# A change to a kernel

A Trainium2 kernel in raw Bass. Each change is traced through the code before it is run; then its result is given, and at the end why.

## The inputs

From the reference program:

~~~python
kernel_name = 'mk_cond_seq_d2_seqx_r8_4e9589'
~~~

The reference program's inputs, by name, type and shape:

~~~text
x: float32 [16, 128, 144]
cond_1152: float32 [16, 144]
L0_cond_w_adaln: float32 [144, 864]
L0_cond_b_adaln: float32 [864]
L0_cond_w_qkv: float32 [144, 432]
L0_cond_b_qkv: float32 [432]
L0_cond_w_proj: float32 [144, 144]
L0_cond_b_proj: float32 [144]
L0_cond_w_gate: float32 [144, 4]
L0_cond_w1: float32 [4, 144, 576]
L0_cond_b1: float32 [4, 576]
L0_cond_w2: float32 [4, 576, 144]
L0_cond_b2: float32 [4, 144]
L1_cond_ln1_w: float32 [144]
L1_cond_ln1_b: float32 [144]
L1_cond_wq: float32 [144, 144]
L1_cond_wk: float32 [144, 144]
L1_cond_wv: float32 [144, 144]
L1_cond_wo: float32 [144, 144]
L1_cond_wo_b: float32 [144]
L1_cond_ln2_w: float32 [144]
L1_cond_ln2_b: float32 [144]
L1_cond_fc1_w: float32 [144, 576]
L1_cond_fc1_b: float32 [576]
L1_cond_fc2_w: float32 [576, 144]
L1_cond_fc2_b: float32 [144]
L1_cond_ada_w: float32 [144, 864]
L1_cond_ada_b: float32 [864]
~~~

## The kernel

This version passes the check below. Parts that the changes do not touch are left out, as marked.

~~~python
from contextlib import ExitStack
import concourse.bass as bass
from concourse import mybir
ALU = mybir.AluOpType
ACT = mybir.ActivationFunctionType
AX = mybir.AxisListType
F32 = mybir.dt.float32
F32R = mybir.dt.float32r
BF16 = mybir.dt.bfloat16
P = 128
BATCH, SEQ, C = 16, 128, 144
HEADS, HD = 16, 9
EXPERTS, HID = 4, 576
SCALE = HD ** -0.5
EPS = (1e-6, 1e-5)
CM = P
CR = C - CM
SLOT = 32
NS = P // SLOT
G = 4
NG = BATCH // G
# ... lines 22 to 28 stand in the diff
MROWS = SROWS + 2
CT = HD * HEADS
ROWS8 = 8 * HEADS
VW = 32
MT0 = EXPERTS * HID // P
MT1 = 5
MSET = (0, 1, 3, 4)
def build(nc, x, cond, w_adaln, b_adaln, w_qkv, b_qkv, w_proj, b_proj, w_gate, w1, b1, w2, b2,
          ln1_w, ln1_b, wq, wk, wv, wo, wo_b, ln2_w, ln2_b, fc1_w, fc1_b, fc2_w, fc2_b,
          ada_w, ada_b, out):
    qk_dram = nc.dram_tensor("qk_scratch", [G, 2, PARTS, CT, SEQ], BF16).ap()
    gate_dram = nc.dram_tensor("gate_scratch", [2, 2, BATCH, C], F32).ap()
    with ExitStack() as ctx:
        def sb(name, shape, dt=F32):
            return ctx.enter_context(nc.sbuf_tensor(name, shape, dt))
# ... lines 44 to 51 stand in the diff
        stats = sb("stats", [P, G, 6])
        msum, mdif, sq2, mean, vdif, vown = [sb(n, [P, G]) for n in
# ... lines 54 to 57 left out
        xn = sb("xn", [P, G, CM])
        xr = sb("xr", [P, G, NS, SLOT])
# ... lines 60 to 69 left out
        lnm = sb("lnm", [P, 4])
        lnr = sb("lnr", [P, 4])
        c_nat = sb("c_nat", [BATCH, C + 1])
        c_tmp = sb("c_tmp", [BATCH, 3 * C])
        cT = sb("cT", [P, BATCH])
        cTr = sb("cTr", [CR + 1, BATCH])
        gates = sb("gates", [BATCH, 2, 2 * C])
# ... lines 77 to 83 left out
        wqk_hi = [sb(f"wqk_hi{l}", [P, 2 * C], F32R) for l in range(2)]
        wqk_lo = [sb(f"wqk_lo{l}", [P, 2 * C], F32R) for l in range(2)]
        wqk_r = [sb(f"wqk_r{l}", [P, 2 * C], F32R) for l in range(2)]
        wv_r = [sb(f"wv_r{l}", [P, C], F32R) for l in range(2)]
        wo_m = [sb(f"wo_m{l}", [P, C]) for l in range(2)]
        wo_r = [sb(f"wo_r{l}", [CR + 1, C]) for l in range(2)]
# ... lines 90 to 101 left out
        w2_sb = sb("w2_sb", [P, EXPERTS * MT1, C])
# ... lines 103 to 105 left out
        hid4 = sb("hid4", [P, GT])
        NA = 6 * C
        ada_m = [hid[:, (2 * l) * NA:(2 * l + 1) * NA] for l in range(2)]
        ada_r = [hid[0:CR + 1, (2 * l + 1) * NA:(2 * l + 2) * NA] for l in range(2)]
        o = 4 * NA
        s1 = hid[:, o:o + N0]
        s1r = hid[:, o + N0:o + 2 * N0]
        o += 2 * N0
        sf = hid[:, o:o + N1]
        sfr = hid[:, o + N1:o + 2 * N1]
        parts = sb("parts", [P, 3, PARTS, GT], BF16)
        resid = sb("resid", [P, GT])
        QA = sb("QA", [P, G, HEADS, SEQ], BF16)
        KA = sb("KA", [P, G, HEADS, SEQ], BF16)
        V = sb("V", [P, G, HEADS, VW])
# ... lines 121 to 156 left out
        def need(eng, name, value):
            if isinstance(value, int) and value <= 0:
                return
            eng.wait_ge(s[name], value)
        def xt(t):
            return xs[:, bass.ds(t * C, C)] if not isinstance(t, int) else xs[:, t * C:(t + 1) * C]
        def col(tile, ph, t):
            return tile[:, ph, t:t + 1] if isinstance(t, int) else tile[:, ph, bass.ds(t, 1)]
        def following(ph, g):
# ... lines 166 to 172 stand in the diff
                own = k < G
                if pos + LEAD < QUADS * G or (own and not last):
                    yield "MAX", pos + LEAD
                if own:
                    yield "SCORE", pos
                if not last and pos in (3, 4, 5):
                    yield "QK_PARTS", pos - 3
                if not last and pos in (5, 8, 12):
                    yield "LOAD", (1, (5, 8, 12).index(pos))
                if pos - 1 < QUADS * G and not (first and pos == 0):
                    yield "PV", pos - 1
                if q == 2 and (k + 1 < G or (own and not last)):
# ... lines 185 to 192 stand in the diff
                if pos == 0:
                    yield "V3", 0
# ... lines 195 to 214 stand in the diff
                    yield "QK", t
                    yield "QK_PARTS", t
                for j in range(G):
                    yield "LOAD", (0, j)
# ... lines 219 to 235 stand in the diff
                    yield "LOGITS", 0
                if not (first and m < 4):
                    yield "UP", m
                if L == 0 and m == 6:
                    yield "LOGITS_T", 0
                if L == 0 and m == 10:
                    yield "MIX", 0
# ... lines 243 to 257 left out
        def phases(eng, setup, attention, mlp):
            def group(order, stage, L, g):
                for what, i in order:
                    if what == "MLP":
                        mlp(*i, L, 0)
                    elif what == "START":
                        attention(*i, L + 1, 0, True)
                    else:
                        stage(what, i, L, g)
            setup()
# ... lines 268 to 274 stand in the diff
                group(mlp_order(L, True, False), mlp, L, 0)
                with eng.Fori(1, NG - 1) as g:
                    group(mlp_order(L, False, False), mlp, L, g)
                group(mlp_order(L, False, True), mlp, L, NG - 1)
        def after(ph, g):
            return (ph + 1, 0) if isinstance(g, int) and g == NG - 1 else (ph, g + 1)
        def inputs_used(eng, ph, g):
            if isinstance(g, int) and g == 0:
# ... lines 283 to 287 left out
        def rows(t):
            return P if t < 2 else 2 * HEADS
# ... lines 290 to 296 left out
        def _(sp):
# ... lines 298 to 301 left out
            def load_ada(L, w, b):
                done = s[f"ld_ada{L}"]
                sp.dma_start(ada_m[L], w[0:CM, :]).then_inc(done, 16)
                sp.dma_start(ada_r[L][0:CR, :], w[CM:C, :]).then_inc(done, 16)
                sp.dma_start(ada_r[L][CR:CR + 1, :], b.unsqueeze(0)).then_inc(done, 16)
            load_ada(0, w_adaln, b_adaln)
            sp.dma_start(sq[0][:, :], w_qkv[0:CM, :]).then_inc(s["ld_qkv0"], 16)
            need(sp, "zeroed", 1)
            for k in range(NS):
# ... lines 311 to 329 stand in the diff
                        sp.dma_start(sqr[1][SLOT * k:SLOT * k + CR, i * C:(i + 1) * C],
                                     w[CM:C, :]).then_inc(s["ld_qkv1"], 16)
                e = w1.rearrange("e c h -> c e h")
# ... lines 333 to 340 stand in the diff
                    sp.dma_start(s1r[a:a + CR, :].rearrange("p (e h) -> p e h", e=EXPERTS),
                                 e[CM:C]).then_inc(s["ld_w1"], 16)
                    sp.dma_start(s1r[a + CR:a + CR + 1, :], b1f).then_inc(s["ld_w1"], 16)
                    sp.dma_start(sgr[a:a + CR, :], w_gate[CM:C, :]).then_inc(s["ld_w1"], 16)
                    sp.dma_start(sfr[a:a + CR, :], fc1_w[CM:C, :]).then_inc(s["ld_f1"], 16)
                    sp.dma_start(sfr[a + CR:a + CR + 1, :], fc1_b.unsqueeze(0)).then_inc(s["ld_f1"], 16)
                half = P // 2
                for e in range(EXPERTS):
                    m, odd = MT1 * e, e % 2
                    sp.dma_start(w2_sb[:, m + odd:m + odd + 4, :],
                                 w2[e, odd * half:odd * half + 4 * P, :].rearrange("(m p) c -> p m c", p=P)
                                 ).then_inc(s["ld_w2"], 16)
                    if odd:
                        sp.dma_start(w2_sb[half:P, m, :], w2[e, 0:half, :]).then_inc(s["ld_w2"], 16)
                    else:
                        sp.dma_start(w2_sb[0:half, m + 4, :], w2[e, 4 * P:HID, :]).then_inc(s["ld_w2"], 16)
                sp.dma_start(b2_sb[:, :, :], b2.partition_broadcast(P)).then_inc(s["ld_w2"], 16)
                sp.dma_start(f2_sb[:, 0:4, :],
                             fc2_w[0:4 * P, :].rearrange("(m p) c -> p m c", p=P)).then_inc(s["ld_w2"], 16)
                sp.dma_start(f2_sb[0:HID - 4 * P, 4, :], fc2_w[4 * P:HID, :]).then_inc(s["ld_w2"], 16)
                sp.dma_start(f2_sb[HID - 4 * P:HID - 4 * P + 1, 4, :],
                             fc2_b.unsqueeze(0)).then_inc(s["ld_w2"], 16)
# ... lines 363 to 375 left out
            def load_qk(a, j):
# ... lines 377 to 385 left out
                for p in range(PARTS):
                    r = p * PARTS * HD
                    sp.dma_start(KA[r:r + PARTS * HD, j, :, :].rearrange("p h t -> p (h t)"),
                                 qk_dram[j, 1, p].rearrange("(d h) t -> d (h t)", h=HEADS)
                                 .partition_broadcast(PARTS)).then_inc(qk_ld[j], 16)
            def load_gate(L, which, g, dst, name, done, count):
                need(sp, done, count)
# ... lines 393 to 411 stand in the diff
                if what == "LOAD":
                    load_qk(a + i[0], i[1])
            def mlp(what, i, L, g):
                m = NG * L + g
                if what == "GATE_LOAD":
                    load_gate(L, 1, g, g_mlp, "g_mlp_ld", "x_mlp", G * m)
                if what == "DOWN" and i == G - 1 and L == 1:
                    need(sp, "x_mlp", G * m + G)
                    t = G * g
                    ov = out.rearrange("b p c -> p b c")
                    dst = ov[:, t:t + G, :] if isinstance(g, int) else ov[:, bass.ds(t, G), :]
# ... lines 423 to 429 stand in the diff
            gp = nc.gpsimd
            gp.memset(ident[:, :], 0.0)
            gp.memset(identb[:, :], 0.0)
            gp.memset(xr[:, :, :, :], 0.0)
            gp.memset(minus_half[:, :], -0.5)
            gp.memset(lnr[:, 0:1], 1.0)
            gp.memset(lnr[:, 1:2], 0.0)
            gp.memset(lnr[:, 2:3], 1.0)
            gp.memset(lnr[:, 3:4], 0.0).then_inc(s["pooled"], 1)
            pool.wait_ge(s["pooled"], 1)
            for m in (ident, identb):
                gp.affine_select(out=m[:, :], in_=m[:, :], compare_op=ALU.not_equal, fill=1.0, base=0,
                                 pattern=[[-1, P]], channel_multiplier=1)
            gp.memset(xr[:, :, :, CR:CR + 1], 1.0).then_inc(s["pooled"], 1)
            gp.memset(V[:, :, :, :], 0.0).then_inc(s["pooled"], 1)
            pool.wait_ge(s["pooled"], 3)
# ... lines 446 to 451 stand in the diff
                                 ALU.subtract).then_inc(s["split_s"], 1)
                pool.wait_ge(s["split_s"], 3 * n + 1)
                for i in range(2):
                    a = SLOT * (2 * i + 1)
                    gp.tensor_tensor(rest[a:a + SLOT, :], srcr[a:a + SLOT, :],
                                     rest[a:a + SLOT, :].bitcast(F32),
                                     ALU.subtract).then_inc(s["split_s"], 1)
                    pool.wait_ge(s["split_s"], 3 * n + 2 + i)
            def inverse_deviation(ph, g):
                n = NG * ph + g
                need(pool, "aggr_s", n + 1)
                gp.tensor_tensor(rstd[:, :], var_eps[:, :], minus_half[:, :],
                                 ALU.pow).then_inc(s["rstd_s"], 1)
# ... lines 465 to 469 left out
            def attention(what, i, L, g, start=False):
# ... lines 471 to 483 left out
            def mlp(what, i, L, g):
# ... lines 485 to 490 left out
                for j in range(G):
# ... lines 492 to 494 left out
                    wcol = cw[:, j, :].unsqueeze(2).to_broadcast([P, EXPERTS, C])
                    need(pool, "b2_s", 3 * t - 1)
                    gp.tensor_tensor(bw[:, :, :], b2_sb[:, :, :], wcol, ALU.mult).then_inc(s["b2_s"], 1)
                    need(pool, "b2_s", 3 * t + 1)
                    gp.tensor_tensor(bw2[:, :, :], bw[:, 0:2, :], bw[:, 2:4, :],
                                     ALU.add).then_inc(s["b2_s"], 1)
                    need(pool, "b2_s", 3 * t + 2)
# ... lines 502 to 508 stand in the diff
            def h_main(ph, g):
                n = NG * ph + g
                inputs_used(act, ph, g)
                if isinstance(n, int) and n == 0:
                    act.wait_ge(s["mod_read"], 1)
                need(act, "T_done", 2 * n + 1)
                for j in range(G):
                    t = G * g + j
                    last = sc.activation(h32[:, j * SEQ:(j + 1) * SEQ], PREP[:, j * SEQ:(j + 1) * SEQ],
                                         ACT.Identity, bias=col(b_main, ph, t), scale=col(a_main, ph, t))
                last.then_inc(s["h_main"], 1)
            def h_round(ph, g, rest):
                n = NG * ph + g
                if rest:
                    need(act, "h_rest", n + 1)
                    sc.copy(hR[:, :], r32[:, :]).then_inc(s["r_hi"], 1)
# ... lines 525 to 536 stand in the diff
                sc.copy(parts[0:n, t, 1, :], resid[0:n, :]).then_inc(s["part_b"], 1)
            def v_out(a, k):
                need(act, "v_mm", 2 * a + k + 1)
                if isinstance(a, int) and a == 0 and k == 0:
                    act.wait_ge(s["pooled"], 4)
                if k == 0:
                    need(act, "pv_mm", 16 * (a - 1) + 12)
                    sc.copy(V[:, 0:G - 1, :, 0:HD].rearrange("p j h d -> p (j h) d"),
                            PREP[:, 0:(G - 1) * C].rearrange("p (h d) -> p h d", d=HD)
                            ).then_inc(s["v_ready"], 1)
                else:
                    need(act, "v3_ready", a)
                    sc.copy(v_last[:, :], PREP[:, 0:C]).then_inc(s["v_ready"], 1)
# ... lines 550 to 554 left out
            def m_out(B, j):
                need(act, "mt_mm", B + 1)
                need(act, "m_ld", 16 * B)
                sc.copy(mT[:, :], SMALL[0:2 * HEADS, 0:SEQ // 2].bitcast(BF16)).then_inc(s["mt_c"], 1)
# ... lines 559 to 565 left out
            def o_out(B, j):
                need(act, "pv_mm", 4 * B + 4)
                need(act, "o_T", B)
                sc.copy(osb[:, :], bank[O_BANK[j % 2]][:, :]).then_inc(s["o_ev"], 1)
            def a_out(B, o_bank):
                need(act, "a_T", B + 1)
                need(act, "proj_mm", B)
                sc.copy(aT[:, :], o_bank[:, 0:SEQ])
# ... lines 574 to 589 stand in the diff
                if what == "SCORE":
                    exp_quad(16 * a + i, i % 2)
# ... lines 592 to 595 left out
                if what == "ATT_T":
                    a_out(G * a + i, bank[O_BANK[i % 2]])
                if what == "V":
# ... lines 599 to 601 left out
                if what == "H_MAIN":
                    h_main(*after(2 * L, g))
# ... lines 604 to 613 stand in the diff
                        act.wait_ge(s["ld_w1"], 16 * (2 + 3 * NS))
                        sc.copy(w1_hi[:, :], s1)
                        sc.copy(w1_r[:, :], s1r).then_inc(s["wsplit"], 1)
                    if g == NG - 1 and what == "GATE_LOAD":
                        act.wait_ge(s["ld_f1"], 16 * (1 + 2 * NS))
                        for dst, src in ((wg_hi[:, :], sg[:, :]), (wg_r[:, :], sgr[:, :]),
                                         (f1_hi[:, :], sf), (f1_r[:, :], sfr)):
                            last = sc.copy(dst, src)
                        last.then_inc(s["wsplit"], 1)
            def mlp(what, i, L, g):
                if what == "LOGITS":
                    need(act, "gl_mm", g + 1)
                    need(act, "lg_T", g)
                    sc.copy(lgT[:, :], SMALL[0:EXPERTS, :]).then_inc(s["gl_c"], 1)
# ... lines 628 to 635 left out
                if what == "UP" and L == 1:
# ... lines 637 to 641 left out
                    dst = hid[:, i * GT:(i + 1) * GT] if i < 4 else hid4[0:n, :]
                    sc.activation(dst, bank[i % 4][0:n, :], ACT.Gelu).then_inc(s["f1_gelu"], 1)
                if what == "MIX":
                    need(act, "gate_e", g + 1)
                    sc.activation(ex[:, :, :], dl[:, :, :], ACT.Exp).then_inc(s["gate_x"], 1)
                if what == "H_MAIN":
                    h_main(*after(2 * L + 1, g))
                if what in ("H_REST", "H_SPLIT"):
                    h_round(*after(2 * L + 1, g), what == "H_SPLIT")
            def start():
                setup()
# ... lines 653 to 658 stand in the diff
            v = nc.vector
            done = [0]
# ... lines 661 to 664 left out
            def weights(L):
                dve.wait_ge(s["ld_qkv%d" % L], NQKV[L])
                for src, dst in ((sq[L], wp32), (sqr[L], wr32)):
                    sv = src[:, 0:2 * C].rearrange("p (w h d) -> p w d h", w=2, d=HD)
                    for w in range(2):
                        v.tensor_copy(dst[:, w * ROWS8:(w + 1) * ROWS8].rearrange("p (d h) -> p d h", d=8),
                                      sv[:, w, 0:8, :])
                    last = v.tensor_copy(dst[:, 2 * ROWS8:2 * C].rearrange("p (w h) -> p w h", w=2),
                                         sv[:, :, 8, :])
                step(last)
                v.tensor_copy(wqk_hi[L][:, :], wp32[:, :])
                v.tensor_copy(wqk_r[L][:, :], wr32[:, :])
                step(v.tensor_copy(wv_r[L][:, :], sqr[L][:, 2 * C:3 * C]))
                v.tensor_tensor(wqk_lo[L][:, :], wp32[:, :], wqk_hi[L][:, :].bitcast(F32), ALU.subtract)
                for k in (1, 3):
                    a, b = SLOT * k, SLOT * (k + 1)
                    v.tensor_tensor(wqk_r[L][a:b, :], wr32[a:b, :], wqk_r[L][a:b, :].bitcast(F32),
                                    ALU.subtract)
                    last = v.tensor_tensor(wv_r[L][a:b, :], sqr[L][a:b, 2 * C:3 * C],
                                           wv_r[L][a:b, :].bitcast(F32), ALU.subtract)
# ... lines 685 to 694 stand in the diff
                    shr, sclr = bk[:, 64 + 32 * i:80 + 32 * i], bk[:, 80 + 32 * i:96 + 32 * i]
                    v.tensor_scalar(a_main[:, ph, :], scl, 1.0, None, ALU.add)
                    v.tensor_copy(b_main[:, ph, :], sh)
                    v.tensor_scalar(a_rest[:, ph, :], sclr, mask[:, 0:1], mask[:, 1:2], ALU.mult, ALU.add)
                    step(v.tensor_scalar(b_rest[:, ph, :], shr, mask[:, 0:1], None, ALU.mult))
                    if L == 1:
                        for a, b, ln in ((a_main, b_main, lnm), (a_rest, b_rest, lnr)):
                            step(v.scalar_tensor_tensor(b[:, ph, :], a[:, ph, :], ln[:, 2 * i + 1:2 * i + 2],
                                                        b[:, ph, :], ALU.mult, ALU.add))
                            step(v.tensor_scalar(a[:, ph, :], a[:, ph, :], ln[:, 2 * i:2 * i + 1], None,
                                                 ALU.mult))
                v.tensor_copy(c_tmp[:, 0:1], c_tmp[:, C:C + 1]).then_inc(s["mod_read"], 1)
            def norm(ph, g):
# ... lines 708 to 728 left out
                v.scalar_tensor_tensor(vdif[:, :], mdif[:, :], 0.25, mdif[:, :], ALU.mult, ALU.mult)
                v.tensor_scalar(vown[:, :], sq2[:, :], 1.0 / C, EPS[ph // 2], ALU.mult,
# ... lines 731 to 736 stand in the diff
                    dve.wait_ge(s["pooled"], 2)
                for j in range(G):
                    x_ = xt(G * g + j)
                    v.tensor_scalar(xn[:, j, :], x_[:, 0:CM], mean[:, j:j + 1], rstd[:, j:j + 1],
                                    ALU.subtract, ALU.mult)
                    last = v.tensor_scalar(xr[:, j, :, 0:CR],
                                           x_[:, CM:C].unsqueeze(1).to_broadcast([P, NS, CR]),
                                           mean[:, j:j + 1], rstd[:, j:j + 1], ALU.subtract, ALU.mult)
                last.then_inc(s["normed"], 1)
            def h_rest(ph, g):
# ... lines 747 to 749 left out
                for j in range(G):
                    t = G * g + j
                    last = v.tensor_scalar(r32[:, j * SEQ:(j + 1) * SEQ], PREP[:, j * SEQ:(j + 1) * SEQ],
                                           col(a_rest, ph, t), col(b_rest, ph, t), ALU.mult, ALU.add)
                last.then_inc(s["h_rest"], 1)
            def h_split(ph, g):
                n = NG * ph + g
                need(dve, "h_hi", n + 1)
                v.tensor_tensor(hlo[:, :], h32[:, :], hhi[:, :].bitcast(F32), ALU.subtract)
                need(dve, "r_hi", n + 1)
# ... lines 760 to 770 stand in the diff
                if q == 0:
                    need(dve, "msplit", 2 * B)
                v.tensor_reduce(mx[:, HQ * q:HQ * (q + 1)],
                                bank[S_BANK[q % 2]][:, :].rearrange("p (h k) -> p h k", k=SEQ),
# ... lines 775 to 799 left out
            def gating(g):
# ... lines 801 to 803 left out
                v.tensor_copy(lg[:, :, :].rearrange("p j e -> p (j e)"),
                              SMALL[:, 0:G * EXPERTS]).then_inc(s["gate_s"], 1)
# ... lines 806 to 835 left out
            def experts_residual(g, j, pair):
# ... lines 837 to 842 left out
                for e in (2 * pair, 2 * pair + 1):
# ... lines 844 to 846 left out
                    src = bank[O_BANK[e // 2]][:, (e % 2) * C:(e % 2 + 1) * C]
# ... lines 848 to 867 left out
            def setup():
                v.memset(sqr[0][:, :], 0.0)
                v.memset(sqr[1][:, :], 0.0).then_inc(s["zeroed"], 1)
                v.memset(c_nat[:, C:C + 1], 1.0)
                step(v.memset(mask[:, :], 0.0))
# ... lines 873 to 892 stand in the diff
                a = NG * L + g
# ... lines 894 to 912 stand in the diff
                    attention_residual(a + i // G, G * g + i, B + i, i % G, bank[O_BANK[i % 2]])
# ... lines 914 to 919 stand in the diff
                    h_split(*after(2 * L + 1, g))
# ... lines 921 to 931 left out
        def _(pe):
            te = nc.tensor
            def transposes(ph, g, rest):
# ... lines 935 to 940 left out
                for j in range(G):
                    src = xr[:, j, :, :].rearrange("p s c -> p (s c)") if rest else xn[:, j, :]
                    last = te.transpose(PREP[:, j * SEQ:(j + 1) * SEQ], src, ident[:, :])
                last.then_inc(s["T_done"], 1)
            def product(dst, hi, lo, rest, cols):
                te.matmul(dst, lo[:, cols], hhi[:, :], start=True, stop=False)
# ... lines 947 to 959 stand in the diff
                else:
                    need(pe, "v_ready", 2 * a + 1)
                for c, j in enumerate(((0, 1, 2), (3,))[k]):
                    dst, tok = PREP[:, c * C:(c + 1) * C], slice(j * SEQ, (j + 1) * SEQ)
                    te.matmul(dst, h32[:, tok], sq[L][:, 2 * C:3 * C], start=True, stop=False)
                    last = te.matmul(dst, hR[:, tok], wv_r[L][:, :], start=False, stop=True)
# ... lines 966 to 1006 left out
            def att_T(B, o_bank):
                need(pe, "an_s", B + 1)
                te.transpose(o_bank[:, 0:SEQ], an[:, 0:CM], ident[:, :])
                te.transpose(o_bank[0:CR + 1, SEQ:2 * SEQ], an[:, CM:C + 1], ident[:, :]).then_inc(s["a_T"], 1)
            def project(L, B, o_bank):
                need(pe, "a_c", B + 1)
# ... lines 1013 to 1045 stand in the diff
                if L == 1 and start and what == "MAX" and i == 0:
                    need(pe, "gelu", MT0 * NG)
                    need(pe, "gate_s", 4 * NG)
# ... lines 1049 to 1058 stand in the diff
                    need(pe, "v_ready", 2 * a + 2)
                    transposes(*after(2 * L, g), False)
                if what == "H_REST":
# ... lines 1062 to 1074 stand in the diff
                    scores_T(B + i // QUADS, i // QUADS % G, i % QUADS)
                if what == "PV":
                    weigh(a + i // (QUADS * G), B + i // QUADS, i // QUADS % G, i % QUADS)
                if what == "OUT_T":
                    out_T(B + i, bank[O_BANK[i % 2]])
# ... lines 1080 to 1097 left out
            def down_experts(g, j, pair):
# ... lines 1099 to 1103 left out
                for e in (2 * pair, 2 * pair + 1):
                    dst = bank[O_BANK[pair]][:, (e % 2) * C:(e % 2 + 1) * C]
# ... lines 1106 to 1110 left out
            def down(g, j):
# ... lines 1112 to 1115 left out
                dst = bank[O_BANK[j % 2]][:, 0:C]
                for m in range(MT1):
                    n = P if m < 4 else HID - 4 * P + 1
                    src = hid[:, m * GT + j * SEQ:m * GT + (j + 1) * SEQ] if m < 4 \
# ... lines 1120 to 1122 left out
            def mlp(what, i, L, g):
# ... lines 1124 to 1173 left out
~~~

## The check

Each version is built for the chip and then run in the instruction-level simulator with its race detector on. The run must end, and the outputs must be finite and agree with the reference within bounds. A version can fail by a data race, a semaphore race, a deadlock, NaN or inf, wrong values, a read of memory that it has not written, or a refusal by the build. The simulator fills memory that was never written with NaN and refuses most reads of bytes that still belong to an earlier tile. The race detector takes semaphore waits and drains, with what follows from them, as order. Queue order serves between TensorE's matmuls and transposes, except in the row-tile case below; on another engine it does not order a compute instruction's write after an earlier compute instruction's read, whatever the distance. It also counts as data races, when nothing orders them, two engines on one PSUM bank and 32-partition quadrant, reads included; two matmuls from different row tiles of one tiling mode into one bank and quadrant; and two Pool instructions in which different Q7 cores both read or both write the same 16 partitions, the cores being counted from each operand's start partition. A wait on an engine's compute instruction covers its earlier compute instructions. Most reads of SBUF or PSUM bytes last written under another tensor's name are refused, padding included.

## Change 1, to the kernel above

~~~diff
--- before.py
+++ after.py
@@ -22,7 +22,7 @@
 GT = G * SEQ
 QUADS = 4
 HQ = HEADS // QUADS
-AHEAD = 2
+AHEAD = 3
 LEAD = 6
 PARTS = 3
 SROWS = PARTS * PARTS * HD
@@ -44,8 +44,10 @@
         def sem(name):
             return ctx.enter_context(nc.semaphore(name))
         bank = [ctx.enter_context(nc.psum_tensor(f"bank{i}", [P, 512], F32)) for i in range(8)]
-        MOD_BANK = (0, 3)
         S_BANK, ST_BANK, O_BANK, PREP, SMALL = (0, 1), (2, 3), (4, 5), bank[6], bank[7]
+        MOD_BANK = (bank[0][:, 0:P], PREP[:, 0:P])
+        GATE_BANK = (bank[4][:, 0:2 * C], PREP[:, P:P + 2 * C])
+        START_BANK = (PREP, bank[1], bank[2])
         xs = sb("xs", [P, BATCH * C])
         ident = sb("ident", [P, P])
         identb = sb("identb", [P, P], BF16)
@@ -166,7 +168,7 @@
             if isinstance(g, int) and g == NG - 1:
                 return (ph + 1, 0) if ph < 3 else None
             return ph, g + 1
-        def attention_order(first, last):
+        def attention_order(first, last, mod_too=False):
             tail = mlp_prefix(last)
             for pos in range(0 if first else -AHEAD, QUADS * (G + 1) if last else QUADS * G - AHEAD):
                 k, q = pos // QUADS, pos % QUADS
@@ -185,8 +187,11 @@
                     yield "MAX_T", k + 1
                 if not (first and k < 1) and q > 0:
                     yield ("OUT_T", "ATT_T", "PROJ")[q - 1], k - 1
+                if pos == -3:
+                    yield "V", (0, 1)
+                    yield "NORM", 1
                 if pos == -2:
-                    yield "NORM", 1
+                    yield "NORM_APPLY", 1
                 if pos == -1:
                     yield "LOAD", (0, 3)
                     yield "H_MAIN", 1
@@ -195,20 +200,23 @@
                     yield "H_REST", 1
                 if pos == 1:
                     yield "H_SPLIT", 1
-                if pos == 5:
+                if pos == 3:
                     yield "GATE_LOAD", 0
                 if not last and pos in (2, 3, 4):
                     yield "QK", pos - 2
-                if not last and pos in (12, 13):
-                    yield "V", (1, pos - 12)
+                if not last and pos == 12:
+                    yield "V", (1, 0)
+                if mod_too and 7 <= pos < 7 + MOD_STEPS:
+                    yield "MOD", pos - 7
                 if not own:
                     yield from tail[q]
+        MOD_STEPS = 5
         def mlp_prefix(last):
             if not last:
                 return None
             return [[("MLP", s_) for s_ in part] for part in
-                    (OVERLAP[0:3], OVERLAP[3:4], OVERLAP[4:5], OVERLAP[5:])]
-        OVERLAP = [("GATE_LOAD", 0), ("NORM", 1), ("UP", 0), ("UP", 1), ("UP", 2), ("UP", 3)]
+                    (OVERLAP[0:4], OVERLAP[4:5], OVERLAP[5:6], OVERLAP[6:])]
+        OVERLAP = [("GATE_LOAD", 0), ("NORM", 1), ("NORM_APPLY", 1), ("UP", 0), ("UP", 1), ("UP", 2), ("UP", 3)]
         def attention_start(L):
             if L == 0:
                 for t in range(3):
@@ -219,17 +227,20 @@
                 yield "V", (0, 0)
                 yield "V", (0, 1)
             yield "NORM", 1
+            yield "NORM_APPLY", 1
             for p in range(LEAD):
                 yield "MAX", p
                 if p == 2:
                     yield "H_MAIN", 1
                 if p == 3:
                     yield "MAX_T", 0
+            yield "STARTED", 0
         def mlp_order(L, first, last):
             if not first:
                 yield "GATE_LOAD", 0
                 if not (last and L == 1):
                     yield "NORM", 1
+                    yield "NORM_APPLY", 1
             tiles = MT0 if L == 0 else MT1
             for m in range(tiles):
                 if L == 0 and m == 4:
@@ -268,7 +279,7 @@
             for L in range(2):
                 for what, i in attention_start(L):
                     attention(what, i, L, 0, True)
-                group(attention_order(True, False), attention, L, 0)
+                group(attention_order(True, False, mod_too=L == 0), attention, L, 0)
                 with eng.Fori(1, NG - 1) as g:
                     group(attention_order(False, False), attention, L, g)
                 group(attention_order(False, True), attention, L, NG - 1)
@@ -311,19 +322,19 @@
                 sp.dma_start(sqr[0][SLOT * k:SLOT * k + CR, :], w_qkv[CM:C, :]).then_inc(s["ld_qkv0"], 16)
                 sp.dma_start(sqr[0][SLOT * k + CR:SLOT * k + CR + 1, :],
                              b_qkv.unsqueeze(0)).then_inc(s["ld_qkv0"], 16)
-            load_ada(1, ada_w, ada_b)
-            need(sp, "pooled", 1)
-            for i, v in enumerate((ln1_w, ln1_b, ln2_w, ln2_b)):
-                sp.dma_start(lnm[:, i:i + 1], v[0:CM].unsqueeze(1)).then_inc(s["ld_ln"], 16)
-                for k in range(NS):
-                    sp.dma_start(lnr[SLOT * k:SLOT * k + CR, i:i + 1],
-                                 v[CM:C].unsqueeze(1)).then_inc(s["ld_ln"], 16)
             sp.dma_start(xd[:, G:], xv[:, G:]).then_inc(s["ld_x"], 16)
-            for L, (w, b) in enumerate(((w_proj, b_proj), (wo, wo_b))):
-                sp.dma_start(wo_m[L][:, :], w[0:CM, :]).then_inc(s["ld_wo"], 16)
-                sp.dma_start(wo_r[L][0:CR, :], w[CM:C, :]).then_inc(s["ld_wo"], 16)
-                sp.dma_start(wo_r[L][CR:CR + 1, :], b.unsqueeze(0)).then_inc(s["ld_wo"], 16)
             def load_late():
+                for L, (w, b) in enumerate(((w_proj, b_proj), (wo, wo_b))):
+                    sp.dma_start(wo_m[L][:, :], w[0:CM, :]).then_inc(s["ld_wo"], 16)
+                    sp.dma_start(wo_r[L][0:CR, :], w[CM:C, :]).then_inc(s["ld_wo"], 16)
+                    sp.dma_start(wo_r[L][CR:CR + 1, :], b.unsqueeze(0)).then_inc(s["ld_wo"], 16)
+                load_ada(1, ada_w, ada_b)
+                need(sp, "pooled", 1)
+                for i, v in enumerate((ln1_w, ln1_b, ln2_w, ln2_b)):
+                    sp.dma_start(lnm[:, i:i + 1], v[0:CM].unsqueeze(1)).then_inc(s["ld_ln"], 16)
+                    for k in range(NS):
+                        sp.dma_start(lnr[SLOT * k:SLOT * k + CR, i:i + 1],
+                                     v[CM:C].unsqueeze(1)).then_inc(s["ld_ln"], 16)
                 for i, w in enumerate((wq, wk, wv)):
                     sp.dma_start(sq[1][:, i * C:(i + 1) * C], w[0:CM, :]).then_inc(s["ld_qkv1"], 16)
                     for k in range(NS):
@@ -333,8 +344,7 @@
                 sp.dma_start(s1.rearrange("p (e h) -> p e h", e=EXPERTS), e[0:CM]).then_inc(s["ld_w1"], 16)
                 sp.dma_start(sg[:, :], w_gate[0:CM, :]).then_inc(s["ld_w1"], 16)
                 sp.dma_start(sf, fc1_w[0:CM, :]).then_inc(s["ld_f1"], 16)
-                need(sp, "zeroed", 2)
-                need(sp, "pooled", 4)
+                need(sp, "pooled", 5)
                 b1f = b1.rearrange("e h -> (e h)").unsqueeze(0)
                 for k in range(NS):
                     a = SLOT * k
@@ -393,19 +403,20 @@
                 src = gate_dram[L, which, bass.ds(G * g, G), :] if not isinstance(g, int) \
                     else gate_dram[L, which, G * g:G * (g + 1), :]
                 sp.dma_start(dst[:, :, :], src.partition_broadcast(P)).then_inc(s[name], 16)
-            def setup():
-                load_late()
+            def store_gates(L):
+                need(sp, "gate_c", 2 * L + 2)
+                sp.dma_start(gate_dram[L].rearrange("w b c -> b w c"),
+                             gates[:, L, :].rearrange("b (w c) -> b w c", w=2)).then_inc(s["gate_st"], 16)
+                need(sp, "gate_st", 16 * (L + 1))
             def attention(what, i, L, g, start=False):
                 a = NG * L + g
                 if what == "GATE_LOAD":
                     load_gate(L, 0, g, g_att, "g_att_ld", "x_att", G * a)
-                if start and what == "MAX" and i == LEAD - 1 and L == 0:
-                    for l in range(2):
-                        need(sp, "gate_c", 2 * l + 2)
-                        sp.dma_start(gate_dram[l].rearrange("w b c -> b w c"),
-                                     gates[:, l, :].rearrange("b (w c) -> b w c", w=2)
-                                     ).then_inc(s["gate_st"], 16)
-                    need(sp, "gate_st", 32)
+                if L == 0 and what == "STARTED":
+                    store_gates(0)
+                    load_late()
+                if what == "MOD" and i == MOD_STEPS - 1:
+                    store_gates(1)
                 nxt = a if start else a + 1
                 if what == "QK_PARTS":
                     store_parts(nxt, i)
@@ -423,7 +434,7 @@
                     src = xs[:, t * C:(t + G) * C] if isinstance(g, int) \
                         else xs[:, bass.ds(t * C, G * C)]
                     sp.dma_start(dst, src.rearrange("p (b c) -> p b c", c=C)).then_inc(s["st_out"], 16)
-            phases(sp, setup, attention, mlp)
+            phases(sp, lambda: None, attention, mlp)
             sp.wait_ge(s["st_out"], 16 * NG)
         @block.gpsimd
         def _(pool):
@@ -446,6 +457,10 @@
             gp.memset(V[:, :, :, HD:HD + 1], 1.0)
             gp.memset(sgr[:, :], 0.0)
             gp.memset(beat[:, :, :, :], 0.0)
+            gp.memset(s1r, 0.0)
+            gp.memset(sfr, 0.0)
+            gp.memset(w2_sb[:, MT1 - 1:MT1 + 1, :], 0.0)
+            gp.memset(w2_sb[:, 3 * MT1 - 1:3 * MT1 + 1, :], 0.0)
             gp.memset(an[:, C:C + 1], 1.0).then_inc(s["pooled"], 1)
             def split(n, hi, lo, rest, src, srcr):
                 gp.tensor_tensor(lo[:, :], src, hi[:, :].bitcast(F32),
@@ -502,7 +517,13 @@
                     need(pool, "acc_s", 4 * (t - 2) + 1)
                     gp.tensor_tensor(bias2[:, j % 2, :], bw2[:, 0, :], bw2[:, 1, :],
                                      ALU.add).then_inc(s["b2_s"], 1)
-            phases(pool, lambda: inverse_deviation(0, 0), attention, mlp)
+            def setup():
+                inverse_deviation(0, 0)
+                pool.wait_ge(s["pooled"], 4)
+                pool.wait_ge(s["rstd_s"], 1)
+                gp.memset(KA[64:96, :, :, :], -1.0).then_inc(s["pooled"], 1)
+                pool.wait_ge(s["pooled"], 5)
+            phases(pool, setup, attention, mlp)
         @block.scalar
         def _(act):
             sc = nc.scalar
@@ -525,12 +546,12 @@
                 else:
                     need(act, "h_main", n + 1)
                     sc.copy(hhi[:, :], h32[:, :]).then_inc(s["h_hi"], 1)
-            def part_a(a, t):
+            def part_a(a, t, src):
                 n = P if t < 2 else 2 * HEADS
                 if t == 0:
                     need(act, "scr_w", 192 * a)
                 need(act, "qk_mm", 3 * a + t + 1)
-                sc.copy(parts[0:n, t, 0, :], PREP[0:n, :]).then_inc(s["part_a"], 1)
+                sc.copy(parts[0:n, t, 0, :], src[0:n, :]).then_inc(s["part_a"], 1)
             def part_b(a, t):
                 n = P if t < 2 else 2 * HEADS
                 need(act, "part_r", 3 * a + t + 1)
@@ -574,16 +595,17 @@
                 sc.copy(aTr[:, :], o_bank[0:CR + 1, SEQ:2 * SEQ]).then_inc(s["a_c"], 1)
             def gates_out(L):
                 act.wait_ge(s["mod_mm"], 3 * L + 3)
+                if L == 1:
+                    act.wait_ge(s["mod_read"], 2)
                 for w in range(2):
                     sc.copy(gates[:, L, w * C:(w + 1) * C],
-                            bank[O_BANK[L]][0:BATCH, w * C:(w + 1) * C]).then_inc(s["gate_c"], 1)
+                            GATE_BANK[L][0:BATCH, w * C:(w + 1) * C]).then_inc(s["gate_c"], 1)
             def setup():
                 act.wait_ge(s["ld_c"], 16)
                 sc.activation(c_tmp[:, C:2 * C], c_nat[:, 0:C], ACT.Exp, scale=-1.0).then_inc(s["silu"], 1)
                 act.wait_ge(s["cond_T"], 1)
                 sc.copy(cT[:, :], SMALL[:, 0:BATCH])
                 sc.copy(cTr[:, :], SMALL[0:CR + 1, BATCH:2 * BATCH]).then_inc(s["cond_c"], 1)
-                gates_out(0)
             def attention(what, i, L, g, start=False):
                 a = NG * L + g
                 nxt = a if start else a + 1
@@ -604,10 +626,10 @@
                 if what in ("H_REST", "H_SPLIT"):
                     h_round(*after(2 * L, g), what == "H_SPLIT")
                 if what == "QK":
-                    part_a(nxt, i)
+                    part_a(nxt, i, START_BANK[i] if start else PREP)
                 if what == "QK_PARTS":
                     part_b(nxt, i)
-                if start and what == "MAX" and i == LEAD - 1 and L == 0:
+                if what == "MOD" and i == MOD_STEPS - 1:
                     gates_out(1)
                 if L == 0 and not start and isinstance(g, int):
                     if g == 0 and what == "QK_PARTS" and i == 2:
@@ -653,6 +675,7 @@
                 h_main(0, 0)
                 h_round(0, 0, False)
                 h_round(0, 0, True)
+                gates_out(0)
             phases(act, start, attention, mlp)
         @block.vector
         def _(dve):
@@ -685,10 +708,10 @@
                 last.then_inc(s["qk_weights"], 1)
                 dve.wait_ge(s["qk_weights"], L + 1)
             def modulation(L):
-                dve.wait_ge(s["mod_mm"], 3 * L + 1)
+                dve.wait_ge(s["mod_mm"], 1 if L == 0 else 6)
                 if L == 1:
                     dve.wait_ge(s["ld_ln"], NLN)
-                bk = bank[MOD_BANK[L]]
+                bk = MOD_BANK[L]
                 for i in range(2):
                     ph = 2 * L + i
                     sh, scl = bk[:, 32 * i:32 * i + 16], bk[:, 32 * i + 16:32 * i + 32]
@@ -731,6 +754,8 @@
                                 ALU.add).then_inc(s["vars_s"], 1)
                 need(dve, "vars_s", n + 1)
                 v.tensor_tensor(var_eps[:, :], vdif[:, :], vown[:, :], ALU.add).then_inc(s["aggr_s"], 1)
+            def norm_apply(ph, g):
+                n = NG * ph + g
                 need(dve, "rstd_s", n + 1)
                 need(dve, "T_done", 2 * n)
                 if isinstance(n, int) and n == 0:
@@ -760,11 +785,11 @@
                 half = slice(2 * SLOT, P)
                 v.tensor_tensor(hR[half, :], r32[half, :], hR[half, :].bitcast(F32),
                                 ALU.subtract).then_inc(s["h_ready"], 1)
-            def part_r(a, t):
+            def part_r(a, t, src):
                 n = P if t < 2 else 2 * HEADS
                 need(dve, "part_a", 3 * a + t + 1)
                 need(dve, "part_c", 3 * a + t)
-                v.tensor_tensor(resid[0:n, :], PREP[0:n, :], parts[0:n, t, 0, :],
+                v.tensor_tensor(resid[0:n, :], src[0:n, :], parts[0:n, t, 0, :],
                                 ALU.subtract).then_inc(s["part_r"], 1)
             def row_max(B, q):
                 need(dve, "s_mm", 4 * B + q + 1)
@@ -873,20 +898,16 @@
                 for k in range(NS):
                     v.memset(mask[SLOT * k:SLOT * k + CR, 0:1], 1.0)
                     v.memset(mask[SLOT * k:SLOT * k + CR + 1, 1:2], 1.0)
-                v.memset(KA[64:96, :, :, :], -1.0)
-                v.memset(hid4[64:65, :], 1.0)
-                v.memset(w2_sb[:, MT1 - 1:MT1 + 1, :], 0.0)
-                v.memset(w2_sb[:, 3 * MT1 - 1:3 * MT1 + 1, :], 0.0)
-                v.memset(s1r, 0.0)
-                v.memset(sfr, 0.0).then_inc(s["zeroed"], 1)
                 dve.wait_ge(s["silu"], 1)
                 step(v.tensor_scalar(c_tmp[:, 0:C], c_tmp[:, C:2 * C], 1.0, None, ALU.add))
                 step(v.reciprocal(c_tmp[:, 2 * C:3 * C], c_tmp[:, 0:C]))
                 v.tensor_tensor(c_nat[:, 0:C], c_nat[:, 0:C], c_tmp[:, 2 * C:3 * C],
                                 ALU.mult).then_inc(s["silu"], 1)
                 norm(0, 0)
+                norm_apply(0, 0)
                 modulation(0)
                 weights(0)
+                v.memset(hid4[64:65, :], 1.0)
                 h_rest(0, 0)
                 h_split(0, 0)
             def attention(what, i, L, g, start=False):
@@ -894,19 +915,21 @@
                 B = G * a
                 if what == "NORM":
                     norm(*after(2 * L, g))
+                if what == "NORM_APPLY":
+                    norm_apply(*after(2 * L, g))
                 if what == "H_REST":
                     h_rest(*after(2 * L, g))
                 if what == "H_SPLIT":
                     h_split(*after(2 * L, g))
                 if what == "QK":
-                    part_r(a if start else a + 1, i)
+                    part_r(a if start else a + 1, i, START_BANK[i] if start else PREP)
                 if what == "MAX":
                     row_max(B + i // QUADS, i % QUADS)
                     if i % QUADS == QUADS - 1:
                         max_split(B + i // QUADS)
-                    if start and i == LEAD - 1 and L == 0:
-                        modulation(1)
-                        weights(1)
+                if what == "MOD" and i == MOD_STEPS - 1:
+                    modulation(1)
+                    weights(1)
                 if what == "OUT_T":
                     normalise(B + i, bank[O_BANK[i % 2]])
                 if what == "PROJ":
@@ -914,6 +937,8 @@
             def mlp(what, i, L, g):
                 if what == "NORM":
                     norm(*after(2 * L + 1, g))
+                if what == "NORM_APPLY":
+                    norm_apply(*after(2 * L + 1, g))
                 if what == "H_REST":
                     h_rest(*after(2 * L + 1, g))
                 if what == "H_SPLIT":
@@ -947,13 +972,14 @@
                 te.matmul(dst, hi[:, cols], hlo[:, :], start=False, stop=False)
                 te.matmul(dst, rest[:, cols], hR[:, :], start=False, stop=False)
                 return te.matmul(dst, hi[:, cols], hhi[:, :], start=False, stop=True)
-            def qk(ph, g, a, L, t):
+            def qk(ph, g, a, L, t, dst):
                 if t == 0:
                     need(pe, "h_ready", NG * ph + g + 1)
                     need(pe, "qk_weights", L + 1)
-                need(pe, "part_r", 3 * a + t)
+                if dst is PREP:
+                    need(pe, "part_r", 3 * a + t)
                 cols = slice(t * ROWS8, (t + 1) * ROWS8 if t < 2 else 2 * C)
-                product(PREP[0:rows(t), :], wqk_hi[L], wqk_lo[L], wqk_r[L], cols).then_inc(s["qk_mm"], 1)
+                product(dst[0:rows(t), :], wqk_hi[L], wqk_lo[L], wqk_r[L], cols).then_inc(s["qk_mm"], 1)
             def values(a, L, k):
                 if k == 0:
                     need(pe, "part_r", 3 * a + 3)
@@ -1013,33 +1039,38 @@
                 te.matmul(o_bank[:, 0:C], aTr[:, :], wo_r[L][:, :], start=True, stop=False)
                 te.matmul(o_bank[:, 0:C], aT[:, :], wo_m[L][:, :], start=False,
                           stop=True).then_inc(s["proj_mm"], 1)
-            def modulation(L):
+            def modulation(L, steps):
                 pe.wait_ge(s[f"ld_ada{L}"], NADA)
-                bk = bank[MOD_BANK[L]]
+                bk = MOD_BANK[L]
                 def modulate(dst, lo, n):
                     te.matmul(dst, ada_m[L][:, lo:lo + n], cT[:, :], start=True, stop=False)
                     return te.matmul(dst, ada_r[L][:, lo:lo + n], cTr[:, :], start=False, stop=True)
-                for i, k in enumerate(MSET):
-                    modulate(bk[:, 16 * i:16 * i + 16], k * C, CM)
-                    for n in range(NS):
-                        last = modulate(bk[SLOT * n:SLOT * (n + 1), 64 + 16 * i:80 + 16 * i],
-                                        k * C + CM, SLOT)
-                last.then_inc(s["mod_mm"], 1)
-                for w, k in enumerate((2, 5)):
-                    dst = bank[O_BANK[L]][0:BATCH, w * C:(w + 1) * C]
-                    te.matmul(dst, cT[:, :], ada_m[L][:, k * C:(k + 1) * C], start=True, stop=False)
-                    te.matmul(dst, cTr[:, :], ada_r[L][:, k * C:(k + 1) * C], start=False,
-                              stop=True).then_inc(s["mod_mm"], 1)
+                for i in steps:
+                    if i < len(MSET):
+                        k = MSET[i]
+                        modulate(bk[:, 16 * i:16 * i + 16], k * C, CM)
+                        for n in range(NS):
+                            last = modulate(bk[SLOT * n:SLOT * (n + 1), 64 + 16 * i:80 + 16 * i],
+                                            k * C + CM, SLOT)
+                        if i == len(MSET) - 1:
+                            last.then_inc(s["mod_mm"], 1)
+                        continue
+                    for w, k in enumerate((2, 5)):
+                        dst = GATE_BANK[L][0:BATCH, w * C:(w + 1) * C]
+                        te.matmul(dst, cT[:, :], ada_m[L][:, k * C:(k + 1) * C], start=True, stop=False)
+                        te.matmul(dst, cTr[:, :], ada_r[L][:, k * C:(k + 1) * C], start=False,
+                                  stop=True).then_inc(s["mod_mm"], 1)
             def setup():
-                pe.wait_ge(s["pooled"], 4)
+                pe.wait_ge(s["pooled"], 2)
                 pe.wait_ge(s["silu"], 2)
                 te.transpose(SMALL[:, 0:BATCH], c_nat[:, 0:CM], ident[0:BATCH, 0:BATCH])
                 te.transpose(SMALL[0:CR + 1, BATCH:2 * BATCH], c_nat[:, CM:C + 1],
                              ident[0:BATCH, 0:BATCH]).then_inc(s["cond_T"], 1)
                 pe.wait_ge(s["cond_c"], 1)
-                modulation(0)
+                modulation(0, range(4))
                 transposes(0, 0, False)
                 transposes(0, 0, True)
+                modulation(0, (4,))
             def attention(what, i, L, g, start=False):
                 a = NG * L + g
                 B = G * a
@@ -1049,10 +1080,8 @@
                 if L == 1 and what == "PV" and i == 0 and isinstance(g, int) and g == 0:
                     need(pe, "acc_s", 4 * BATCH)
                 if L == 0 and isinstance(g, int) and g == 0 and not start:
-                    if what == "SCORE" and i == 1:
-                        need(pe, "mod_read", 2)
                     if what == "PV" and i == 0:
-                        need(pe, "gate_c", 4)
+                        need(pe, "gate_c", 2)
                     if what == "PROJ" and i == 0:
                         need(pe, "ld_wo", 16 * 6)
                 if what == "H_MAIN":
@@ -1062,13 +1091,17 @@
                     transposes(*after(2 * L, g), True)
                 if what == "QK":
                     if start:
-                        qk(2 * L, g, a, L, i)
+                        qk(2 * L, g, a, L, i, START_BANK[i])
                     else:
-                        qk(2 * L, g + 1, a + 1, L, i)
+                        qk(2 * L, g + 1, a + 1, L, i, PREP)
                 if what == "V":
+                    if L == 0 and isinstance(g, int) and g == 0 and i == (1, 0):
+                        need(pe, "mod_read", 2)
+                        need(pe, "gate_c", 4)
                     values(a + i[0], L, i[1])
-                    if start and L == 0 and i[1] == 1:
-                        modulation(1)
+                if what == "MOD":
+                    need(pe, "part_r", 3 * (a + 2))
+                    modulation(1, (i,))
                 if what == "MAX":
                     scores(a + i // (QUADS * G), B + i // QUADS, i // QUADS % G, i % QUADS)
                 if what == "SCORE":
~~~

### Trace

1. Hunks, in order.
- `AHEAD` becomes 3: the non-first orders run from pos -3, the non-last ones end at pos 12.
- `MOD_BANK` becomes `bank[0][:, 0:P]` and `PREP[:, 0:128]`; `GATE_BANK` is bank 4 and `PREP[:, 128:416]`; `START_BANK` is PREP, bank 1, bank 2.
- Order: `V (0,1)` and NORM at -3, NORM_APPLY at -2, GATE_LOAD at 3, `V (1,0)` at 12, MOD 0..4 at 7..11 for L=0 g=0; `OVERLAP` gains an item; STARTED is added.
- sp: the L=1 loads and the `wo` loads move into `load_late`, run at STARTED; `store_gates` is split per L; the `zeroed` 2 wait is dropped for `pooled` 5.
- Pool: memsets of s1r, sfr, w2_sb and KA move here.
- ACT: `part_a` takes a source; `gates_out(0)` moves to the end of start; `gates_out(1)` goes to MOD 4.
- DVE: `norm_apply` is split off; modulation(1) and weights(1) go to MOD 4.
- PE: `qk` takes a destination; modulation goes by steps; waits are moved.

2. Is the schedule continuous with AHEAD 3? A first order ends at `QUADS*G - 3` = 13 exclusive, so at pos 12; the next group starts at -3, which is its predecessor's 13. At 12, MAX is 18 (next group's 2); at -3, MAX is 3. PV goes 11, then -4, which is block 3, quad 0 of a-1, that is 12. At -3, q = 1, so OUT_T is -2, block 2 of the previous group, as pos 13 would give. SCORE -3 uses `i % 2` = 1, like 13. `V (1,0)` at 12 is followed by `V (0,1)` at -3 with a one greater: the same group. For g=NG-1 that V still runs, since it is not guarded by `last`, and it is needed. The tail slices `[0:4], [4:5], [5:6], [6:]` give UP 0 to UP 3 to the same four quads. Nothing is skipped.

3. GATE_LOAD at pos 3: g_att is read in PROJ, whose -1 block falls at pos 3, before GATE_LOAD in the list. sp waits `x_att` to reach G*a, which that PROJ gives. The next reader is PROJ 0 at pos 7. sp now blocks earlier; at pos 3 MAX 9 is block 2, loaded at the earlier pos 12, so no engine needs a later sp DMA to reach PROJ -1. It closes without a cycle.

4. Splitting norm: `norm` ends at the `aggr_s` increment, Pool answers with `rstd_s`, and `norm_apply` waits `need(dve, "rstd_s", n + 1)`. Every printed NORM on each path is followed by NORM_APPLY before another NORM: start, -3/-2, OVERLAP, mlp_order, setup. Lines 243 to 257 could not hold another without a second norm of the same n. Mean and rstd are not rewritten between the two.

5. PE setup: `pooled` 2 in place of 4. Increment 2 is on the xr ones column, after both affine_selects; a wait covers earlier Pool instructions, so ident and xr are ready. `modulation(0, range(4))` gives `mod_mm` 1 at i=3; DVE waits 1. The transposes follow, then step 4 gives 2 and 3; ACT's `gates_out(0)` waits 3 only after the h rounds. ACT h_main needs `mod_read` 1, which needs `mod_mm` 1. There is no cycle.

6. Who orders KA's memset before the KA loads? The old order came from `load_late` waiting `zeroed` 2 ahead of all LOADs. Now LOAD (0,j) precedes STARTED. Pool does the memset after waits on `pooled` 4 and `rstd_s` 1, then waits `pooled` 5. Rows 64 to 80 are also written by the load (54 to 80 for p=2). The loads follow the stores of the parts, and DVE's `need(dve, "part_c", ...)` shows that another engine reads resid for the third part. The printed DVE and ACT handlers produce part_r, part_a and part_b only, so part_c appears to be Pool's, after its setup; the store and load lines are left out. On that chain, a Pool increment after the `pooled` 5 wait precedes store and load. The start at partition 64 shifts the cores (core 0 writes 64 to 79), and the three waits separate this memset from Pool work on both sides.

7. The other moved memsets: s1r, sfr and w2_sb come before the `pooled` 4 increment; sp writes them after `need(sp, "pooled", 5)`. s1 and sf are disjoint column ranges of hid, and the ada columns end at 4*NA, below s1. `hid4[64:65]` stays on DVE before `h_split`, whose `h_ready` PE awaits long before reading hid4. No Pool operand is in PSUM, which the Trainium skill forbids.

8. Late loads: `load_late` waits `pooled` 1 and 5 and store_gates(0) waits `gate_c` 2, all set by setup code. ACT's `ld_w1` wait is at QK_PARTS 2 (pos 5), after STARTED. PE's MOD waits `ld_ada1`, DVE waits `ld_ln` and `ld_qkv1`, PROJ 0 waits `ld_wo` 96: all issued at STARTED. L=0 gate loads read gate_dram[0], stored and waited (`gate_st` 16). Closed.

9. PREP during MOD, L=0 g=0. PE waits `part_r` 3*(0+2) = 6. Start gives 3 and QK at pos 2, 3, 4 gives 4, 5, 6, so it is met. part_r 6 waits part_a 6, hence covers ACT's earlier PREP reads, and is DVE's own last. MOD 0..3 write columns 0 to 127, MOD 4 columns 128 to 415, inside 512. `mod_mm` goes to 4, then 5, 6; DVE waits 6 before reading, ACT waits `mod_read` 2. So PE, DVE and ACT use the bank in turn, as the Trainium skill's PSUM page asks by bank and quadrant. Each matmul pair opens and closes before the next start, so cleared bits harm no open group. `V (1,0)` at pos 12 waits `mod_read` 2 and `gate_c` 4; those waits depend on no work after pos 11.

10. Old waits removed: SCORE 1 on `mod_read` 2 protected bank 3, no longer a modulation bank. Bank 5 no longer holds gates; bank 4 does, and PV 0 waits `gate_c` 2. Bank 0 was read by DVE modulation(0), before the `h_ready` that the first QK awaits.

11. START_BANK in L=0: banks 1 and 2 have no earlier user. Scores into bank 1 later wait for loads that follow the part_r reads. V (0,0) waits `part_r` 3 for PREP.

12. START_BANK in L=1: attention_start yields QK only for L=0, and the MLP's START calls attention with start True. Can QK 1 write bank 1 while ACT still reads an UP tile? `qk` has no part_r wait there, and START's position is left out. QK 0 waits `h_ready` for ph 2, g 0. That comes from `h_split`, which waits `r_hi` from ACT's `h_round`. That round overwrites hR, the single buffered operand that `product` reads, so in the shared order H_SPLIT must follow the last UP reading it. ACT then has the gelus earlier in its stream, and the wait on `r_hi` covers them. The L=0 gelu lines are left out, but this chain orders them if ACT does them as in L=1.

13. modulation(1) writes ph 2 and 3 columns only, while ACT reads ph 0 and 1; later ph 2 readers sit behind DVE's `normed` and PE's `T_done`. weights(1) rewrites wp32 after weights(0) ended on its `qk_weights` wait.

14. No fault is established. The riskiest new access is the L=1 start QK into banks 1 and 2, closed by `need(pe, "h_ready", NG * ph + g + 1)` through `r_hi`; next is KA's memset against its load, closed by Pool's wait on `pooled` 5. Both lean partly on left-out lines. The forecast is a pass.

Verdict before the run: it passes the check (chance of passing: 80 in 100).

### Result

The version passed the check.

## Why change 1 passed

A near version failed with a data race:

~~~text
PsumBankConflict: PSUM bank conflict (core 0): Activation READ(bank7) and the earlier PE WRITE(bank7) both use PSUM bank 7, partitions 0-31, and nothing orders them: the earlier instruction is PE instruction #296 and engine Activation is only synchronized with PE instructions through #292.
Prior Instruction I-5013 :  PE Matmult out=[dt.float32@bank7_set+112:[[512, 128], [1, 16]]] in=[dt.float32@cTr_set:[[16, 17], [1, 16]], dt.float32@hid_set+3168:[[9216, 17], [1, 128]]] start_tensor_calc=False stop_tensor_calc=True tile_size=(32, 128) tile_position=(0, 0) 
[cut]
~~~

From that version to this one:

~~~diff
--- before.py
+++ after.py
@@ -46,6 +46,6 @@
         bank = [ctx.enter_context(nc.psum_tensor(f"bank{i}", [P, 512], F32)) for i in range(8)]
         S_BANK, ST_BANK, O_BANK, PREP, SMALL = (0, 1), (2, 3), (4, 5), bank[6], bank[7]
-        MOD_BANK = (bank[0][:, 0:P], SMALL[:, P // 2:P // 2 + P])
-        GATE_BANK = (bank[4][:, 0:2 * C], SMALL[:, 3 * P // 2:3 * P // 2 + 2 * C])
+        MOD_BANK = (bank[0][:, 0:P], PREP[:, 0:P])
+        GATE_BANK = (bank[4][:, 0:2 * C], PREP[:, P:P + 2 * C])
         START_BANK = (PREP, bank[1], bank[2])
         xs = sb("xs", [P, BATCH * C])
@@ -596,4 +596,6 @@
             def gates_out(L):
                 act.wait_ge(s["mod_mm"], 3 * L + 3)
+                if L == 1:
+                    act.wait_ge(s["mod_read"], 2)
                 for w in range(2):
                     sc.copy(gates[:, L, w * C:(w + 1) * C],
@@ -707,5 +709,5 @@
                 dve.wait_ge(s["qk_weights"], L + 1)
             def modulation(L):
-                dve.wait_ge(s["mod_mm"], 3 * L + 1)
+                dve.wait_ge(s["mod_mm"], 1 if L == 0 else 6)
                 if L == 1:
                     dve.wait_ge(s["ld_ln"], NLN)
@@ -1094,6 +1096,10 @@
                         qk(2 * L, g + 1, a + 1, L, i, PREP)
                 if what == "V":
+                    if L == 0 and isinstance(g, int) and g == 0 and i == (1, 0):
+                        need(pe, "mod_read", 2)
+                        need(pe, "gate_c", 4)
                     values(a + i[0], L, i[1])
                 if what == "MOD":
+                    need(pe, "part_r", 3 * (a + 2))
                     modulation(1, (i,))
                 if what == "MAX":
~~~

The place most easily broken is the scratch for the second modulation, which now runs in steps amid attention. The near version put it in `SMALL`, bank 7. Its message names a PE matmul into `bank7_set+112`, reading `cTr_set` and `hid_set`: a MOD step. With `SMALL[:, P // 2:P // 2 + P]` starting at 64, column 112 is 64 + 48, the slot of i=3. An Activation read of bank 7, partitions 0-31, had no order after it. Which read is not printed; likely it is `m_out`, which copies `SMALL[0:2 * HEADS, 0:SEQ // 2]`. Its columns 0 to 63 do not overlap 112, but the bank and quadrant are what count, as the message and the PSUM page both say.

Here the scratch is in `PREP`. `need(pe, "part_r", 3 * (a + 2))` is 6, met by the QK at positions 2 to 4, so earlier PREP readers are done. DVE reads only after `mod_mm` 6, ACT only after `mod_read` 2, and PE reuses PREP at `V (1, 0)` only after `mod_read` 2 and `gate_c` 4. The printed order has no other PREP use at positions 7 to 11 of that group. PREP with these waits removed: not run.

On a chip. No chip run of this version is shown, and a pass in the simulator leaves that open.

The trace in hindsight. The forecast was right. Step 9 decided it: `part_r` 6, `mod_mm` 6, `mod_read` 2 and `gate_c` 4 put PE, DVE and ACT in turn on PREP. It did not consider SMALL, where the near version failed, and step 14 named other accesses as riskiest. Step 6 guessed Pool as the producer of `part_c`, and step 12 leaned on left-out lines for the L=0 gelus and START's position; the pass leaves no race there in the simulator, but does not confirm those chains.

To carry over. When PSUM scratch work is spread into a running pipeline, list every engine's access to that bank and quadrant in the window, disjoint columns included, and find a wait on entry, between readers and on exit.
